# A change to a kernel

A Trainium2 kernel in raw Bass. Each change is traced through the code before it is run; then its result is given, and at the end why.

## The inputs

From the reference program:

~~~python
kernel_name = 'mk_hybrid_d1_jaxref_r8_f18a81'
~~~

The reference program's inputs, by name, type and shape:

~~~text
L0_attn_a_hidden_states: float32 [1, 2048, 256]
L0_attn_a_Wq_idx: float32 [256, 256]
L0_attn_a_bq_idx: float32 [256]
L0_attn_a_Wk_idx: float32 [256, 256]
L0_attn_a_bk_idx: float32 [256]
L0_attn_a_idx_w: float32 [4]
L0_attn_a_w_ctrl: float32 [256]
L0_attn_a_b_ctrl: float32 []
L0_attn_a_Wq: float32 [256, 3072]
L0_attn_a_W_dkv: float32 [256, 128]
L0_attn_a_kv_norm_w: float32 [64]
L0_attn_a_W_ukv: float32 [64, 4096]
L0_attn_a_Wo: float32 [2048, 256]
L0_attn_b_w_dkv: float32 [128, 256]
L0_attn_b_w_q: float32 [256, 256]
L0_attn_b_w_uk: float32 [256, 128]
L0_attn_b_w_uv: float32 [256, 128]
L0_attn_b_w_o: float32 [256, 256]
L0_ffn_gate_w: float32 [256, 8]
L0_ffn_w1: float32 [8, 256, 224]
L0_ffn_w2: float32 [8, 224, 256]
L0_ffn_w3: float32 [8, 256, 224]
L0_ffn_sw1: float32 [256, 224]
L0_ffn_sw2: float32 [224, 256]
L0_ffn_sw3: float32 [256, 224]
L0_ffn_expert_bias: float32 [8]
~~~

## The kernel

This version passes the check below. Parts that the changes do not touch are left out, as marked.

~~~python
import itertools
import math
from contextlib import ExitStack
import concourse.bass as bass
from concourse import mybir
F32 = mybir.dt.float32
F32R = mybir.dt.float32r
BF16 = mybir.dt.bfloat16
U32 = mybir.dt.uint32
I32 = mybir.dt.int32
ALU = mybir.AluOpType
ACT = mybir.ActivationFunctionType
AX = mybir.AxisListType
P = 128
S = 2048
D = 256
NT = S // P
KC = D // P
CH = 512
NCH = S // CH
LN_EPS = 1e-5
NEG = -1.0e9
HA, DN, DR, DV, RANK = 16, 128, 64, 128, 64
# ... lines 24 to 28 left out
HB = 16
DHB = D // HB
# ... lines 31 to 38 left out
E, HID, TOPK = 8, 224, 2
EE = E + 1
HH = HID // 2
SLOTS = TOPK * S // P + E - 1
# ... lines 43 to 63 left out
    def wait(self, back=0):
        self.eng.wait_ge(self.sem, self.n - back if back else self.n)
class Phase(ExitStack):
# ... lines 67 to 69 left out
    def sb(self, name, shape, dt=F32):
        return self.enter_context(self.nc.sbuf_tensor(f"{self.tag}_{name}", shape, dt))
    def sem(self, name):
        self.used.append(self.enter_context(self.nc.semaphore(f"{self.tag}_{name}")))
# ... lines 74 to 98 left out
def layernorm(nc, tag, x, xT, bank, ident, mean, rstd, keep=None, gate_w=None, gate_in=None, logits=None, load=None, stats=None):
    DEEP = 4
    with Phase(nc, tag) as phase:
        sb, sem = phase.sb, phase.sem
        known = stats is not None
        if not known:
            stats = sb("stats", [P, NT, 6])
# ... lines 106 to 122 left out
        with nc.Block() as block:
# ... lines 124 to 128 left out
            def _(dve):
                if not known:
                    with dve.Fori(0, NT // DEEP) as i:
                        for p in range(DEEP):
                            at = bass.ds(i * DEEP + p, 1)
                            nc.vector.bn_stats(stats[:, at, :], x[:, at, :]).then_inc(stats_done, 1)
# ... lines 135 to 156 left out
            def _(act):
                def keep_verdict(n):
# ... lines 159 to 161 left out
                    nc.scalar.activation(verdict[n % 2][:], bank[4 + n % 2][0:E, :], ACT.Copy).then_inc(judged_stored, 1)
                act.wait_ge(var_ready, 1)
                nc.scalar.activation(std[:], var[:], ACT.Sqrt).then_inc(std_ready, 1)
                for t in range(NT):
                    act.wait_ge(turned, t + 1)
                    nc.scalar.activation(xT[:, :, t * P:(t + 1) * P], bank[t % DEEP][:, 0:D].rearrange("p (c n) -> p c n", c=KC),
                                         ACT.Copy).then_inc(stored, 1)
# ... lines 169 to 207 left out
def index_mask(nc, arg, x, xT, psum, bank, const, mean, rstd, bias, bias_at, q_rows, q_stored, load_early):
    with Phase(nc, "ix") as phase:
# ... lines 210 to 317 left out
        spare = x[:].rearrange("p t d -> p (t d)")
# ... lines 319 to 341 left out
def index_scores(nc, tag, g, xT, psum, w_q, b_q, q_stack, k_stack, k_lo, q_alone, relu, weight, scores, high, low, q_stored):
# ... lines 343 to 350 left out
    with Phase(nc, tag) as phase:
# ... lines 352 to 361 left out
        def sums(u, h):
# ... lines 363 to 366 left out
        with nc.Block() as block:
# ... lines 368 to 420 left out
            def _(act):
# ... lines 422 to 430 left out
                for u in range(UNITS):
                    for h in range(HI):
# ... lines 433 to 435 left out
                        elif u:
                            act.wait_ge(summed, sums(u - 1, h))
                        nc.scalar.activation(relu[:, h, :], pair(h), ACT.Relu).then_inc(relu_done, 1)
                        if u % 2 and h == 1:
                            act.wait_ge(relu_done, u * HI + 1)
                            nc.scalar.activation(into(u), relu[:, 0, :], ACT.Copy, scale=weight[:, 0:1]).then_inc(weighed, 1)
# ... lines 442 to 444 left out
            def _(dve):
# ... lines 446 to 454 left out
                for u in range(UNITS):
                    for h in range(HI):
# ... lines 457 to 460 left out
                        else:
# ... lines 462 to 464 left out
                            else:
                                dve.wait_ge(summed, sums(u, h - 1))
# ... lines 467 to 470 left out
def index_threshold(nc, tag, g, arg, xT, bank, const, scores, kth, masked, junk_act, row, flag, aim, shift, places, best,
# ... lines 472 to 475 left out
    RING, OUT = 3, len(q_stored)
# ... lines 477 to 493 left out
    with Phase(nc, tag) as phase:
# ... lines 495 to 518 left out
        with nc.Block() as block:
            @block.sync
            def _(sp):
# ... lines 522 to 532 left out
                for n in range(2 * PAIRS):
                    t, i = divmod(n, 2)
                    sp.wait_ge(q_taken, n + 1)
                    sp.dma_start(q_rows[(2 * g + i) * NT + t], q_out[n % OUT][:]).then_inc(q_stored[n % OUT], 16)
# ... lines 537 to 560 left out
            def _(act):
                def heads_store():
                    act.wait_ge(absorbed, 2)
                    act.wait_ge(heads_in, KC * 16)
                    for c in range(KC):
                        nc.scalar.activation(heads_of(1, c), absorbed_of(1, c), ACT.Copy, scale=SCALE_A).then_inc(heads_ready, 1)
                def store_projected(n):
                    if n >= RING:
                        act.wait_ge(flipped, 2 * (n - RING) + 2)
                    for i in range(2):
                        act.wait_ge(projected, 2 * n + i + 1)
                        nc.scalar.activation(q_nat[n % RING][:, i * GH:(i + 1) * GH, :],
                                             project_bank[n % 2 * 2 + i].rearrange("p (h d) -> p h d", h=GH),
                                             ACT.Copy).then_inc(q_ready, 1)
                def store_flipped(n):
                    for i in range(2):
                        m = 2 * n + i
                        act.wait_ge(flipped, m + 1)
                        if m >= OUT:
                            act.wait_ge(q_stored[m % OUT], m // OUT * 16)
                        nc.scalar.activation(q_out[m % OUT][:], flip_bank[i], ACT.Copy).then_inc(q_taken, 1)
# ... lines 582 to 625 left out
            def _(pe):
# ... lines 627 to 654 left out
                nc.tensor.matmul(bank[7][:, 0:1], const["mean"][:], bad_row[:], start=True, stop=True).then_inc(summed, 1)
# ... lines 656 to 831 left out
def prepare_a(nc, arg, x, xT, bank, const, k_hi, k_lo, c_stack, w_out, nowhere, early, early_at, dkv_in, tables_in, uv_in, load_queries, q_stored):
    with Phase(nc, "pa") as phase:
# ... lines 834 to 862 left out
        with nc.Block() as block:
# ... lines 864 to 893 left out
                    last = nc.tensor.transpose(bank[t // 4][:, t % 4 * P:(t % 4 + 1) * P], keys[:, t, :], const["ident"][:])
# ... lines 895 to 909 left out
            def _(act):
                for n in range(4):
                    act.wait_ge(kv_done, n + 1)
                    nc.scalar.activation(raw[:, 4 * n:4 * n + 4, :], bank[n][:].rearrange("p (t n) -> p t n", t=4),
                                         ACT.Copy).then_inc(kv_stored, 1)
                act.wait_ge(ss_ready, 1)
                nc.scalar.activation(rms[:], ss[:], ACT.Sqrt).then_inc(rms_ready, 1)
                def keep(n):
                    act.wait_ge(absorbed, n + 1)
                    nc.scalar.activation(w_out[:, 2 * n:2 * n + 2, :], bank[4 + n % 4].rearrange("p (a n) -> p a n", a=2),
                                         ACT.Copy).then_inc(absorbed_stored, 1)
# ... lines 921 to 924 left out
                for n in range(4):
                    act.wait_ge(turned, n + 1)
                    nc.scalar.activation(k_hi[:, n * CH:(n + 1) * CH], bank[n][:], ACT.Copy).then_inc(hi_done, 1)
                nc.scalar.activation(c_stack[:, :, 0:RANK], keys[:, :, 0:RANK], ACT.Copy).then_inc(c_done, 1)
# ... lines 929 to 931 left out
                nc.scalar.activation(mean_c[:], bank[0][0:RANK, 0:P], ACT.Copy).then_inc(mean_stored, 1)
# ... lines 933 to 968 left out
def order_a(chunks, tri, ring, banks, sums):
# ... lines 970 to 976 left out
    for n, (t, h, c) in enumerate(units):
# ... lines 978 to 984 left out
        if end:
            long = (t % NT + 1) * P * 107 // 128
            put(act, ("exp", t, h), long + 290, long + 480, ("take", t, h, c), *([("invert", t - sums)] if t >= sums else []))
    blocks = [(t, j) for t in range(NT) for j in range(t + 1)]
    for n, (t, j) in enumerate(blocks):
# ... lines 990 to 994 left out
    for t in range(NT):
# ... lines 996 to 998 left out
        put(dve, ("invert", t), 100, 175, *([("exp", t, h) for h in range(GH)] if t else []),
            *([("take_out", t - sums, GH // 2 - 1)] if t >= sums else []))
# ... lines 1001 to 1007 left out
    while any(kind for engine in queue for kind in engine.values()):
        best = None
        for e, engine in enumerate(queue):
            for kind, steps in engine.items():
                if steps and all(one in done for one in steps[0][3]):
                    ready = max((done[one][0] + (same if done[one][1] == e else hop) for one in steps[0][3]), default=0)
# ... lines 1014 to 1017 left out
        order[e].append(step)
    return order
def attention_a(nc, arg, x, xT, bank, const, k_hi, k_lo, c_stack, bias, w_out, nowhere, q_rows, q_row, q_in, stats):
    NG = HA // GH
# ... lines 1022 to 1025 left out
    RING = 3
    OUTS = 2
    DEEP = len(q_row)
    SUMS = 4
    with Phase(nc, "aa") as phase:
# ... lines 1031 to 1035 left out
        pt_hi = [sb(f"pt_hi{n}", [P, GH * P], F32R) for n in range(RING)]
        pt_lo = [sb(f"pt_lo{n}", [P, GH * P], F32R) for n in range(RING)]
        out_t = sb("out_t", [P, GH * P])
        y_out = [sb(f"y_out{p}", [P, 2 * D]) for p in range(GH // 2)]
        chunk_max = [sb(f"chunk_max{p}", [P, GH, NCH]) for p in range(2)]
# ... lines 1041 to 1062 left out
        inv_done = sem("inv_done")
# ... lines 1064 to 1071 left out
        score_bank, turn_bank, out_bank = bank[0:2], bank[2:2 + RING], bank[5:5 + OUTS]
        y_bank = bank[7]
        pe_order, act_order, dve_order, pool_order = order_a(chunks, TB, RING, 2, SUMS)
# ... lines 1075 to 1081 left out
        with nc.Block() as block:
# ... lines 1083 to 1095 left out
            def _(pool):
# ... lines 1097 to 1100 left out
                def clear_empty(i, t):
# ... lines 1102 to 1110 left out
                    nc.gpsimd.tensor_tensor(inv[t % SUMS][:], inv[t % SUMS][:], filled[t % SUMS][:], ALU.mult).then_inc(inv_done, 1)
# ... lines 1112 to 1128 left out
                def before():
                    pool.sem_inc(q_lo_done, DEEP)
                    pool.sem_inc(x_added, 4 * GH)
                    pool.sem_inc(inv_done, SUMS)
# ... lines 1133 to 1136 left out
                def run(i, order):
                    for kind, t, *more in order:
                        if kind == "low_queries":
                            split_queries(*at(i, t))
                        elif kind == "clear":
                            clear_empty(i, t)
                        elif kind == "add":
# ... lines 1144 to 1146 left out
            def _(pe):
# ... lines 1148 to 1159 left out
                def turn(i, t, j):
# ... lines 1161 to 1164 left out
                    for h in range(GH):
                        last = nc.tensor.transpose(turn_bank[(TB[t] + j) % RING][:, h * P:(h + 1) * P],
                                                   prob[t % 2][h][:, j * P:(j + 1) * P], const["ident"][:])
                    last.then_inc(turned, 1)
                def weigh(i, t, j):
                    g, n = i * NT + t, i * TN + TB[t] + j
                    out, ring = out_bank[t % OUTS], (TB[t] + j) % RING
                    pe.wait_ge(pt_lo_done, n + 1 + RING)
# ... lines 1173 to 1178 left out
                def leave(i, t, pair):
# ... lines 1180 to 1182 left out
                    for h in range(2 * pair, 2 * pair + 2):
                        head = i * GH + h
                        last = nc.tensor.matmul(y_bank[:, h % 2 * D:(h % 2 + 1) * D], out_t[:, h * P:(h + 1) * P],
                                                w_out[:, head if isinstance(head, int) else bass.ds(head, 1), :],
                                                start=True, stop=True)
                    last.then_inc(y_ready, 1)
                def before():
                    pe.sem_inc(turned, TN)
                    pe.sem_inc(pv_done, RING)
# ... lines 1192 to 1195 left out
                def run(i, order):
                    for kind, t, *more in order:
                        if kind == "score":
                            score(*at(i, t), *more)
                        elif kind == "turn":
                            turn(i, t, *more)
                        elif kind == "weigh":
                            weigh(i, t, *more)
                        elif kind == "y":
# ... lines 1205 to 1207 left out
            def _(act):
                def split_queries(i, t):
                    act.wait_ge(q_in[t % DEEP], (i * (NT // DEEP) + t // DEEP + 1) * 16)
                    act.wait_ge(scores_ready, i * QN + (QB[t - 1] if t else QB[NT - 1] - QN) + QN)
                    nc.scalar.activation(q_hi[t % 2][:], q_row[t % DEEP][:], ACT.Copy).then_inc(q_hi_done, 1)
# ... lines 1213 to 1220 left out
                def split_turned(i, t, j):
# ... lines 1222 to 1224 left out
                    nc.scalar.activation(pt_hi[(TB[t] + j) % RING][:], turn_bank[(TB[t] + j) % RING], ACT.Copy).then_inc(pt_hi_done, 1)
                def keep(i, t):
                    g = i * NT + t
                    act.wait_ge(pv_done, i * TN + TB[t + 1] + RING)
                    act.wait_ge(y_ready, (g + 1) * (GH // 2))
                    nc.scalar.activation(out_t[:], out_bank[t % OUTS], ACT.Copy).then_inc(kept, 1)
                def take_out(i, t, pair):
# ... lines 1232 to 1234 left out
                    if pair == 0:
                        act.wait_ge(inv_done, g + 1 + SUMS)
                    for h in range(2 * pair, 2 * pair + 2):
                        half = slice(h % 2 * D, (h % 2 + 1) * D)
                        last = nc.scalar.activation(y_out[pair][:, half], y_bank[:, half], ACT.Copy,
# ... lines 1240 to 1248 left out
                def run(i, order):
                    for kind, t, *more in order:
                        if kind == "split":
                            split_queries(*at(i, t))
                        elif kind == "split_turned":
                            split_turned(i, t, *more)
                        elif kind == "exp":
                            exponentials(*at(i, t), *more)
                        elif kind == "keep":
                            keep(i, t)
                        elif kind == "take_out":
# ... lines 1260 to 1262 left out
            def _(dve):
                def take(i, t, h, c):
                    g, n = i * NT + t, i * QN + QB[t] + h * chunks[t] + c
                    w = min(CH, (t + 1) * P - c * CH)
                    if h == 0 and c == 0:
                        dve.wait_ge(inv_done, g + 1)
# ... lines 1269 to 1279 left out
                def split_turned(i, t, j):
                    n = i * TN + TB[t] + j
                    ring = (TB[t] + j) % RING
                    dve.wait_ge(pt_hi_done, n + 1)
                    nc.vector.tensor_tensor(pt_lo[ring][:], turn_bank[(TB[t] + j) % RING], pt_hi[ring][:].bitcast(F32),
                                            ALU.subtract).then_inc(pt_lo_done, 1)
                def invert(i, t):
# ... lines 1287 to 1289 left out
                    nc.vector.reciprocal(inv[t % SUMS][:], total[t % SUMS][:]).then_inc(total_turned, 1)
                def before():
                    dve.sem_inc(scores_out, 2)
                    dve.sem_inc(pt_lo_done, RING)
# ... lines 1294 to 1296 left out
                def run(i, order):
                    for kind, t, *more in order:
                        if kind == "take":
                            take(*at(i, t), *more)
                        elif kind == "low":
                            split_turned(i, t, *more)
                        elif kind == "invert":
                            invert(i, t)
                walk(dve, before, run, dve_order)
                for t in range(NT):
                    dve.wait_ge(x_added, ((NG - 1) * NT + t + 1) * GH + 4 * GH)
                    nc.vector.bn_stats(stats[:, t, :], x[:, t, :])
def prepare_b(nc, arg, xT, bank, weights, loaded, stash, q_stack, k_stack, zeroed, staged, stashed, same_in, after, halves, values):
    with Phase(nc, "pb") as phase:
# ... lines 1311 to 1328 left out
        RING = 4
        FIRST, FIRST_V = NCH, NCH + len(JOBS) * NCH
        ALL = FIRST_V + NT // 2
        with nc.Block() as block:
            @block.sync
            def _(sp):
# ... lines 1335 to 1338 left out
                for j, (name, m) in enumerate(JOBS[0:2]):
                    sp.wait_ge(lo_done, NCH * (j + 1))
                    stage_stacks(sp, (q_stack if name == "q" else k_stack)[0], name,
                                 lambda part, n: (hi, lo)[part == "lo"][j][n * 2 * DHB:(n + 1) * 2 * DHB, :].bitcast(F32),
# ... lines 1343 to 1346 left out
            def _(pool):
# ... lines 1348 to 1353 left out
                nc.gpsimd.memset(values[:, :, :, DHB:], 1.0).then_inc(ones_done, 1)
            @block.tensor
            def _(pe):
                pe.wait_ge(loaded, 4 * 16)
                for n in range(ALL):
                    if n >= RING:
                        pe.wait_ge(stored, n - RING + 1)
                    if FIRST <= n - RING < FIRST_V:
                        pe.wait_ge(lo_done, n - RING - FIRST + 1)
                    out = bank[n % RING]
# ... lines 1364 to 1367 left out
                    elif n < FIRST_V:
                        j, c = divmod(n - FIRST, NCH)
# ... lines 1370 to 1374 left out
                        else:
                            pe.wait_ge(stored, NCH)
# ... lines 1377 to 1385 left out
            def _(act):
                for n in range(ALL):
                    act.wait_ge(done, n + 1)
                    have = bank[n % RING][:]
                    if n < FIRST:
                        into, scale = c_kv[:, n * CH:(n + 1) * CH], 1.0
                    elif n < FIRST_V:
                        j, c = divmod(n - FIRST, NCH)
                        into, scale = hi[j][:, c * CH:(c + 1) * CH], SCALE_B if JOBS[j][0] == "q" else 1.0
                    else:
# ... lines 1396 to 1398 left out
                        into, scale = values[:, :, t:t + 2, 0:DHB].rearrange("p h t d -> p t h d"), 1.0
                        have = have.rearrange("p (t h d) -> p t h d", t=2, d=DHB)
                    nc.scalar.activation(into, have, ACT.Copy, scale=scale).then_inc(stored, 1)
            @block.vector
            def _(dve):
# ... lines 1404 to 1409 left out
                for n in range(FIRST, FIRST_V):
                    j, c = divmod(n - FIRST, NCH)
# ... lines 1412 to 1414 left out
                    nc.vector.scalar_tensor_tensor(out=lo[j][:, cols], in0=bank[n % RING][:], scalar=scale,
                                                   in1=hi[j][:, cols].bitcast(F32),
                                                   op0=ALU.mult, op1=ALU.subtract).then_inc(lo_done, 1)
        def store(sp):
            for j, (name, m) in enumerate(JOBS):
                rows = slice(0, P) if m else slice(GB * DHB, P)
# ... lines 1421 to 1424 left out
def stage_stacks(sp, stacks, name, source, staged):
    for n, stack in enumerate(stacks):
        for place, part in enumerate(("hi", "lo", "hi") if name == "q" else ("hi", "hi", "lo")):
            sp.dma_start(stack[place:P:4, :].bitcast(F32), source(part, n)).then_inc(staged, 16)
def stage_group(sp, g, stash, q_stack, k_stack, staged):
    for name, stacks in (("q", q_stack), ("k", k_stack)):
        stage_stacks(sp, stacks, name,
                     lambda part, n: stash[f"{name}_{part}"][(g * GB + 2 * n) * DHB:(g * GB + 2 * n + 2) * DHB, :], staged)
def same_rows(nc, same, q_stack, k_stack, same_in):
    for n in range(2):
        for half in range(2):
            for which, stack in enumerate((q_stack, k_stack)):
                for row, at in enumerate((R_ALIBI, R_MAX)):
                    nc.gpsimd.dma_start(stack[n][half * 64 + at:half * 64 + at + 1, :].bitcast(F32),
                                        same[row:row + 1, which, :]).then_inc(same_in, 16)
def attention_b(nc, arg, x, xT, psum, bank, const, store, stash, q_stack, k_stack, zeroed, staged, stashed, same_in, after, halves, values, stats):
    NG = HB // GB
    DEEP, LATE = 4, 5
# ... lines 1443 to 1448 stand in the diff
    EVENTS = [(g, c) for g in range(NG) for c in CHUNKS[g]]
    ENDS = [end - 1 for end in itertools.accumulate(4 * (c + 1) for g, c in EVENTS)]
    OWN = [e for e, (g, c) in enumerate(EVENTS) for _ in range(4 * (c + 1))]
    ALL = len(T_QUADS)
    NQ = ALL // NG
    def ahead(i):
        due = [(ALL - NQ, ALL - NQ + LEAD)] + [(ENDS[e] + 1, ENDS[e + 1] + 1 + LEAD - 4 * NCH)
                                               for e in range(len(EVENTS) - NCH, len(EVENTS) - 1)]
        for (at, have), (to, want) in zip(due, due[1:]):
# ... lines 1458 to 1460 left out
    def order():
        steps, turned = [], 0
        pieces = [("s", m, h) for m in range(ALL) for h in range(GB)]
        def turns(upto):
            nonlocal turned
            while turned < len(EVENTS) and GB * (ENDS[turned] + 1) <= upto:
                steps.append(("turn", turned))
                turned += 1
        for n in range(GB * LEAD):
            steps.append(pieces[n])
            if n % GB == GB - 1:
                turns(n + 1 - GB)
        for i in range(ALL + 3):
            fresh = pieces[ahead(i):ahead(i + 1)]
            for pair in ((0, 1), (3, 2)):
                if i < ALL:
                    steps += [("t", i, h) for h in pair]
                steps += fresh[:1]
                fresh = fresh[1:]
            if 1 <= i <= ALL:
                steps += [("weigh", i - 1, h) for h in range(GB)]
                if i - 1 in ENDS:
                    steps.append(("keep", ENDS.index(i - 1)))
            steps += fresh
# ... lines 1485 to 1503 stand in the diff
        w_out = sb("w_out", [P, KC, D])
        part_max = [sb(f"part_max{p}", [P, 4 * GB, NCH]) for p in range(2)]
        row_max = [sb(f"row_max{p}", [P, 4 * GB]) for p in range(2)]
        neg_max = [sb(f"neg_max{p}", [4 * GB, P], F32R) for p in range(2)]
        prob = [[sb(f"prob{p}{h}", [P, CH]) for h in range(GB)] for p in range(2)]
        o_rows = [sb(f"o_rows{p}", [P, CH]) for p in range(2)]
        o_sums = sb("o_sums", [P, NT, HB, DHB + 1])
        o = [xT[:, 0, p * D:(p + 1) * D] for p in range(DEEP)]
        o_t = [xT[:, 1, p * D:(p + 1) * D].rearrange("p (c n) -> p c n", c=KC) for p in range(DEEP)]
        same_loaded = sem("same_loaded")
        w_out_in = sem("w_out_in")
        s_ready = sem("s_ready")
        s_used = sem("s_used")
        max_ready = sem("max_ready")
        max_in = [sem(f"max_in{p}") for p in range(2)]
        t_ready = sem("t_ready")
        t_taken = sem("t_taken")
        pv_done = sem("pv_done")
        kept = sem("kept")
        inv_done = sem("inv_done")
        o_done = sem("o_done")
        o_turned = sem("o_turned")
        o_t_done = sem("o_t_done")
# ... lines 1527 to 1533 stand in the diff
            @block.sync
            def _(sp):
                store(sp)
                sp.wait_ge(stashed[3], 2 * 16)
                sp.dma_start(same[0:2, :, :], arg["b_same"]).then_inc(same_loaded, 16)
                sp.wait_ge(zeroed[1], 4)
                stage_group(sp, 1, stash, q_stack[1], k_stack[1], staged[1])
                sp.dma_start(w_out[:], arg["b_o_T"].rearrange("(c p) n -> p c n", p=P)).then_inc(w_out_in, 16)
# ... lines 1542 to 1545 left out
            def _(pool):
                def send(e):
                    g, c = EVENTS[e]
                    pool.wait_ge(t_taken, SLOT[("turn", e)] + 1)
# ... lines 1550 to 1563 left out
                for e in range(FIRST_EVENTS, len(EVENTS)):
                    send(e)
            @block.tensor
            def _(pe):
                def score(m, h):
                    g, t, part = S_QUADS[m]
                    w, piece = min(CH, (t + 1) * P - part * CH), PIECE[("s", m, h)]
                    out, at = s_bank[piece % PIECES], slice(base(h), base(h) + R_MAX)
# ... lines 1572 to 1574 left out
                        pe.wait_ge(same_in[g % 2], SAME_ROWS * 16)
                    if piece >= PIECES:
                        pe.wait_ge(s_used, piece - PIECES + 1)
                    diag = part == t // 4
                    if diag:
                        here = slice(base(h), base(h) + 64)
                        for a in range(2):
                            nc.tensor.matmul(out[:, w - P:w], halves[here, a, :], after[here, 0, a, :],
                                             start=a == 0, stop=False, skip_group_check=True)
# ... lines 1584 to 1593 stand in the diff
                    wait_home(slot)
                    nc.tensor.transpose(bank[HOME[slot]][0:4 * GB, 0:P], row_max[e % 2][:], const["ident"][:]).then_inc(t_ready, 1)
                def transposed_score(i, h):
                    g, c, kb = T_QUADS[i]
                    q0 = max(c * CH, kb * P)
                    w, slot = (c + 1) * CH - q0, SLOT[("t", i, h)]
                    out, at = bank[HOME[slot]], slice(base(h), base(h) + R_MAX + 1)
                    q, k = q_stack[g % 2][h // 2], k_stack[g % 2][h // 2]
                    if kb == 0 and h == 0:
                        e = OWN[i]
                        pe.wait_ge(max_in[e % 2], (e // 2 + 1) * GB * 16)
                    wait_home(slot)
# ... lines 1606 to 1613 left out
                def weigh(i, h):
# ... lines 1615 to 1617 left out
                    pe.wait_ge(t_taken, SLOT[("t", i, h)] + 1)
# ... lines 1619 to 1621 left out
                    last = nc.tensor.matmul(o_bank[32 * h:32 * h + DHB + 1, at:at + w], values[:, g * GB + h, kb, :],
                                            prob[i % 2][h][:, 0:w], start=kb == 0, stop=kb == 4 * c + 3,
                                            skip_group_check=True)
                    if h == GB - 1:
                        last.then_inc(pv_done, 1)
                def flip(e):
                    slot = SLOT[("flip", e)]
                    pe.wait_ge(kept, e + 1)
                    wait_home(slot)
                    for j in range(CH // P):
# ... lines 1632 to 1643 stand in the diff
                    if what[0] == "s":
                        score(*what[1:])
                    elif what[0] == "t":
                        transposed_score(*what[1:])
                    elif what[0] == "turn":
                        turn_max(what[1])
                    elif what[0] == "weigh":
# ... lines 1651 to 1670 stand in the diff
                    g, c, kb = T_QUADS[i]
                    w, slot = (c + 1) * CH - max(c * CH, kb * P), SLOT[("t", i, h)]
                    act.wait_ge(t_ready, slot + 1)
                    if i >= 2 and h == 0:
                        act.wait_ge(pv_done, i - 1)
                    nc.scalar.activation(prob[i % 2][h][:, 0:w], bank[HOME[slot]][:, 0:w], ACT.Exp).then_inc(t_taken, 1)
                def negate(e):
                    slot = SLOT[("turn", e)]
                    act.wait_ge(t_ready, slot + 1)
                    if e >= 2:
                        act.wait_ge(max_in[e % 2], e // 2 * GB * 16)
                    nc.scalar.activation(neg_max[e % 2][:], bank[HOME[slot]][0:4 * GB, 0:P], ACT.Copy,
                                         scale=-1.0).then_inc(t_taken, 1)
                def keep(e):
                    g, c = EVENTS[e]
                    act.wait_ge(pv_done, ENDS[e] + 1)
                    if e >= 2:
                        act.wait_ge(t_ready, SLOT[("flip", e - 2)] + 1)
                    nc.scalar.activation(o_rows[e % 2][:], o_bank, ACT.Copy).then_inc(kept, 1)
                def store_sums(e):
                    (g, c), slot = EVENTS[e], SLOT[("flip", e)]
                    act.wait_ge(t_ready, slot + 1)
# ... lines 1693 to 1698 stand in the diff
                for what in STEPS:
                    if what[0] == "t":
                        exponential(*what[1:])
                    elif what[0] == "turn":
                        negate(what[1])
                    elif what[0] == "keep":
# ... lines 1705 to 1716 stand in the diff
                    (g, t, part), piece = S_QUADS[m], PIECE[("s", m, h)]
                    at = 4 * h + t % 4
                    e = OWN[m]
                    w = min(CH, (t + 1) * P - part * CH)
                    dve.wait_ge(s_ready, piece + 1)
                    nc.vector.tensor_reduce(part_max[e % 2][:, at, part:part + 1], s_bank[piece % PIECES][:, 0:w],
                                            AX.X, ALU.max).then_inc(s_used, 1)
                    if m in ENDS and h == GB - 1:
                        dve.wait_ge(s_used, piece + 1)
                        if e >= 2:
                            dve.wait_ge(t_ready, SLOT[("turn", e - 2)] + 1)
                        nc.vector.tensor_reduce(row_max[e % 2][:], part_max[e % 2][:, :, 0:t // 4 + 1], AX.X,
                                                ALU.max).then_inc(max_ready, 1)
# ... lines 1730 to 1752 stand in the diff
    ALL = NT + SLOTS
    DEEP = 4
    CHUNK = 4
    BEHIND = 7
    AHEAD = 4
    COUNT_AFTER, INVERT_AFTER = 3, (11, 12)
    with Phase(nc, tag) as phase:
        sb, sem = phase.sb, phase.sem
        top = sb("top", [P, NT])
# ... lines 1762 to 1776 left out
        slot = sb("slot", [P, TOPK, NT])
# ... lines 1778 to 1818 left out
        up_bank, turn_bank, y_bank, flip_bank = bank[0:2], bank[2:4], bank[4:6], bank[6:8]
# ... lines 1820 to 1823 left out
        def routed_walk(step):
            for like in range(NT, ALL + 3):
                step(like // 4, like % 4, like)
        def there(like, lag, first=0, last=ALL):
            return first <= like - lag < last
        with nc.Block() as block:
# ... lines 1830 to 1866 left out
            def _(pe):
                owners = {}
                def know(first):
                    if first == NT:
                        pe.wait_ge(owners_known, 1)
                    last = min(first + AHEAD, ALL)
# ... lines 1873 to 1877 left out
                def count():
# ... lines 1879 to 1881 left out
                    nc.tensor.matmul(totals, const["mean"][:], chosen[:].rearrange("p t e -> p (t e)"),
# ... lines 1883 to 1890 left out
                def flip(i, n, tile):
                    pe.wait_ge(fetched[n], (i - NT // 4) * 16 + 16)
                    pe.wait_ge(xs_done, tile - NT + 1)
                    for c in range(KC):
                        last = nc.tensor.transpose(flip_bank[n % 2][:, c * P:(c + 1) * P], rows_in[n][:, c * P:(c + 1) * P],
                                                   const["ident"][:])
# ... lines 1897 to 1912 left out
                def turn(n, tile):
                    pe.wait_ge(h_done, tile + 1 + 2)
                    pe.wait_ge(h_t_done, tile + 1)
                    for c in range(2):
                        last = nc.tensor.transpose(turn_bank[n % 2][0:HH, c * P:(c + 1) * P],
                                                   h[n % 2][:, c * HH:(c + 1) * HH], const["ident"][:])
# ... lines 1919 to 1927 left out
                def step(i, n, like):
                    tile = i * 4 + n
                    if there(like, 0, NT):
                        flip(i, n, tile)
                    if there(like, 1):
                        up(n + 1, tile - 1, like - 1)
                    if like in range(NT, ALL, AHEAD):
# ... lines 1935 to 1952 left out
            def _(act):
                act.sem_inc(h_t_done, 2)
                def step(i, n, like):
                    tile = i * 4 + n
                    if there(like, 0, NT):
                        act.wait_ge(flipped, tile - NT + 1)
                        act.wait_ge(up_done, tile + 1)
                        nc.scalar.activation(xs[n % 2][:], flip_bank[n % 2][:, 0:D].rearrange("p (c n) -> p c n", c=KC),
                                             ACT.Copy).then_inc(xs_done, 1)
# ... lines 1962 to 1970 left out
                    if there(like, 2):
                        act.wait_ge(turned, tile - 2 + 1 + 2)
                        act.wait_ge(down_done, tile - 2 + 1)
                        nc.scalar.activation(h_t[n % 2][:], turn_bank[n % 2][0:HH, 0:2 * P].rearrange("p (c n) -> p c n", c=2),
                                             ACT.Copy).then_inc(h_t_done, 1)
# ... lines 1976 to 1982 left out
            def _(dve):
# ... lines 1984 to 2013 left out
                def find(m):
# ... lines 2015 to 2019 left out
                    step(reduce(slot[:, m, :], part[:], AX.X, ALU.add))
# ... lines 2021 to 2030 left out
                def lanes(m):
                    flat = [P, NT, P]
                    tensor(in_lane[:, m], lane[:].unsqueeze(1).to_broadcast(flat),
                           slot[:, m, :].unsqueeze(2).to_broadcast(flat), ALU.is_equal).then_inc(tagged_done, 1)
# ... lines 2035 to 2042 left out
                step(nc.vector.reciprocal(top[:], top[:]))
# ... lines 2044 to 2101 left out
                step(scalar(tile_of[:], slot[:], 1.0 / P, (0.5 - P / 2.0) / P, ALU.mult, ALU.add))
# ... lines 2103 to 2107 left out
                step(nc.vector.scalar_tensor_tensor(out=slot[:], in0=tile_of[:], scalar=-float(P), in1=slot[:],
# ... lines 2109 to 2143 left out
                for n in range(NT // CHUNK):
# ... lines 2145 to 2149 left out
                    if stats is not None:
                        dve.wait_ge(added, n + 1)
                        for t in range(n * CHUNK, (n + 1) * CHUNK):
                            nc.vector.bn_stats(stats[:, t, :], x[:, t, :])
def program(nc, arg, out):
    with ExitStack() as ctx:
        def sb(name, shape, dt=F32, scope=None):
            return (scope or ctx).enter_context(nc.sbuf_tensor(name, shape, dt))
        psum = ctx.enter_context(nc.psum_tensor("psum", [P, 8 * CH], F32))
        bank = [psum[:, n * CH:(n + 1) * CH] for n in range(8)]
        x = sb("x", [P, NT, D])
        xT = sb("xT", [P, KC, S])
        const = {"ident": sb("ident", [P, P]), "causal": sb("causal", [P, P], BF16), "mean": sb("mean", [P, P])}
        causal_wide = sb("causal_wide", [P, P])
        mean, rstd = sb("row_mean", [P, NT]), sb("row_rstd", [P, NT])
        stats = sb("stats", [P, NT, 6])
# ... lines 2166 to 2171 left out
        with nc.Block() as block:
            @block.sync
            def _(sp):
                sp.dma_start(x[:], arg["hidden"].rearrange("(t p) d -> p t d", p=P)).then_inc(x_in, 16)
                sp.dma_start(const["ident"][:], arg["ident"]).then_inc(x_in, 16)
# ... lines 2177 to 2179 left out
            def _(dve):
                nc.vector.memset(const["mean"][:], 1.0 / S)
                dve.wait_ge(x_in, 3 * 16)
                nc.vector.tensor_copy(const["causal"][:], causal_wide[:])
        with ExitStack() as a:
# ... lines 2185 to 2188 left out
            q_stored = [[ctx.enter_context(nc.semaphore(f"q_stored{g}{n}")) for n in range(4)] for g in range(NT // GT)]
# ... lines 2190 to 2203 left out
            index_mask(nc, arg, x, xT, psum, bank, const, mean, rstd, bias, bias_at, q_rows, q_stored, load_early)
# ... lines 2205 to 2212 left out
            w_out = sb("wa_out", [P, HA, D], F32, a)
            nowhere = sb("nowhere", [P, D], F32, a)
            prepare_a(nc, arg, x, xT, bank, const, k_hi, k_lo, c_stack, w_out, nowhere, early, early_at, dkv_in, tables_in, uv_in, load_queries, q_stored[-1])
# ... lines 2216 to 2257 left out
            after, halves = b.sb("after", [P, 2, 2, P], BF16), b.sb("halves", [P, 2, P], BF16)
# ... lines 2259 to 2321 left out
    after = np.stack([np.where(col > row, HIDE, 0.0), np.where(row > col, HIDE, 0.0)])
# ... lines 2323 to 2337 left out
~~~

## The check

Each version is built for the chip and then run in the instruction-level simulator with its race detector on. The run must end, and the outputs must be finite and agree with the reference within bounds. A version can fail by a data race, a semaphore race, a deadlock, NaN or inf, wrong values, a read of memory that it has not written, or a refusal by the build. The simulator fills memory that was never written with NaN and refuses most reads of bytes that still belong to an earlier tile.

## Change 1, to the kernel above

~~~diff
--- before.py
+++ after.py
@@ -1443,6 +1443,7 @@
     RING, PIECES = 4, 3
     LEAD = 19
     FIRST_EVENTS = 2
+    INSIDE = 6
     CHUNKS = [list(range(NCH))] * (NG - 1) + [list(range(NCH))[::-1]]
     T_QUADS = [(g, c, kb) for g in range(NG) for c in CHUNKS[g] for kb in range(4 * (c + 1))]
     S_QUADS = [(g, t, part) for g in range(NG) for c in CHUNKS[g] for t in range(4 * c, 4 * c + 4) for part in range(c + 1)]
@@ -1485,19 +1486,16 @@
             turns(ahead(i))
             if i - 2 in ENDS:
                 steps.append(("flip", ENDS.index(i - 2)))
-        return steps
+            if ALL - 3 <= i <= ALL:
+                steps.append(("out", i - ALL + 3))
+            if i == ALL:
+                steps += [("out", k) for k in range(4, INSIDE)]
+        return steps + [("out", k) for k in range(INSIDE, NT + 2)]
     STEPS = order()
     SLOT = {what: n for n, what in enumerate(w for w in STEPS if w[0] in ("t", "turn", "flip"))}
     PIECE = {what: n for n, what in enumerate(w for w in STEPS if w[0] == "s")}
     SLOTS_USED, PIECES_USED = len(SLOT), len(PIECE)
-    LAST_S = max(n for n, what in enumerate(STEPS) if what[0] == "s")
-    FREED = min(SLOT[what] for what in STEPS[LAST_S:] if what in SLOT)
-    HOME, LEFT, last_in = [], [], {}
-    for slot in range(SLOTS_USED):
-        home = PIECES + slot % RING if slot < FREED else (slot - FREED) % (PIECES + RING)
-        HOME.append(home)
-        LEFT.append(last_in.get(home, -1) + 1)
-        last_in[home] = slot
+    HOME = [PIECES + slot % RING for slot in range(SLOTS_USED)]
     with Phase(nc, "ab") as phase:
         sb, sem = phase.sb, phase.sem
         same = xT
@@ -1527,7 +1525,13 @@
         out_done = sem("out_done")
         x_done = sem("x_done")
         s_bank, o_bank = bank[0:PIECES], bank[7]
-        turn_bank, out_bank = bank[0:DEEP], bank[DEEP:2 * DEEP]
+        spare = [n for n in range(PIECES, PIECES + RING) if n != HOME[SLOT[("flip", len(EVENTS) - 1)]]]
+        TURN = [0 if k < INSIDE else (0, spare[0], spare[1])[k % 3] for k in range(NT)]
+        OUT = [1 + k % 2 if k < INSIDE else (1, 2, spare[2])[k % 3] for k in range(NT)]
+        turn_bank, out_bank = [bank[n][:, 0:D] for n in TURN], [bank[n][:, 0:D] for n in OUT]
+        def left(homes, k):
+            return max([j + 1 for j in range(k) if homes[j] == homes[k]], default=0)
+        TILES = [t for c in CHUNKS[-1] for t in range(4 * c, 4 * c + 4)]
         def base(h):
             return h % 2 * 64
         with nc.Block() as block:
@@ -1584,10 +1588,8 @@
                     nc.tensor.matmul(out[:, 0:w], q[at, t * P:(t + 1) * P], k[at, part * CH:part * CH + w],
                                      start=not diag, stop=True, skip_group_check=True).then_inc(s_ready, 1)
                 def wait_home(slot):
-                    if slot == FREED:
-                        pe.wait_ge(s_used, PIECES_USED)
-                    if LEFT[slot]:
-                        pe.wait_ge(t_taken, LEFT[slot])
+                    if slot >= RING:
+                        pe.wait_ge(t_taken, slot - RING + 1)
                 def turn_max(e):
                     slot = SLOT[("turn", e)]
                     pe.wait_ge(max_ready, e + 1)
@@ -1632,12 +1634,23 @@
                         last = nc.tensor.transpose(bank[HOME[slot]][:, j * P:(j + 1) * P], o_rows[e % 2][:, j * P:(j + 1) * P],
                                                    const["ident"][:])
                     last.then_inc(t_ready, 1)
-                def out_tile(t):
-                    pe.wait_ge(o_t_done, t + 1)
-                    if t >= DEEP:
-                        pe.wait_ge(x_done, t - DEEP + 1)
+                def turn_out(k):
+                    if k == 0:
+                        pe.wait_ge(w_out_in, 16)
+                        pe.wait_ge(s_used, PIECES_USED)
+                    pe.wait_ge(o_done, k + 1)
+                    if left(TURN, k):
+                        pe.wait_ge(o_t_done, left(TURN, k))
                     for c in range(KC):
-                        last = nc.tensor.matmul(out_bank[t % DEEP][:, 0:D], o_t[t % DEEP][:, c, :], w_out[:, c, :],
+                        last = nc.tensor.transpose(turn_bank[k][:, c * P:(c + 1) * P],
+                                                   o[k % DEEP][:, c * P:(c + 1) * P], const["ident"][:])
+                    last.then_inc(o_turned, 1)
+                def project_out(k):
+                    pe.wait_ge(o_t_done, k + 1)
+                    if left(OUT, k):
+                        pe.wait_ge(x_done, left(OUT, k))
+                    for c in range(KC):
+                        last = nc.tensor.matmul(out_bank[k], o_t[k % DEEP][:, c, :], w_out[:, c, :],
                                                 start=c == 0, stop=c == KC - 1)
                     last.then_inc(out_done, 1)
                 for what in STEPS:
@@ -1651,20 +1664,11 @@
                         weigh(*what[1:])
                     elif what[0] == "flip":
                         flip(what[1])
-                pe.wait_ge(w_out_in, 16)
-                pe.wait_ge(t_taken, SLOTS_USED)
-                pe.wait_ge(s_used, PIECES_USED)
-                for t in range(NT + 2):
-                    if t < NT:
-                        pe.wait_ge(o_done, t + 1)
-                        if t >= DEEP:
-                            pe.wait_ge(o_t_done, t - DEEP + 1)
-                        for c in range(KC):
-                            last = nc.tensor.transpose(turn_bank[t % DEEP][:, c * P:(c + 1) * P],
-                                                       o[t % DEEP][:, c * P:(c + 1) * P], const["ident"][:])
-                        last.then_inc(o_turned, 1)
-                    if t >= 2:
-                        out_tile(t - 2)
+                    elif what[0] == "out":
+                        if what[1] < NT:
+                            turn_out(what[1])
+                        if what[1] >= 2:
+                            project_out(what[1] - 2)
             @block.scalar
             def _(act):
                 def exponential(i, h):
@@ -1693,6 +1697,12 @@
                     nc.scalar.activation(o_sums[:, 4 * c:4 * c + 4, g * GB:(g + 1) * GB, :],
                                          bank[HOME[slot]].rearrange("p (j h d) -> p j h d", h=GB, d=32)[:, :, :, 0:DHB + 1],
                                          ACT.Copy).then_inc(t_taken, 1)
+                def keep_turned(k):
+                    act.wait_ge(o_turned, k + 1)
+                    if k >= DEEP:
+                        act.wait_ge(out_done, k - DEEP + 1)
+                    nc.scalar.activation(o_t[k % DEEP], turn_bank[k].rearrange("p (c n) -> p c n", c=KC),
+                                         ACT.Copy).then_inc(o_t_done, 1)
                 act.wait_ge(staged[0], STAGE * 16)
                 for early in range(2):
                     act.wait_ge(stashed[early], 2 * 16)
@@ -1705,12 +1715,8 @@
                         keep(what[1])
                     elif what[0] == "flip":
                         store_sums(what[1])
-                for t in range(NT):
-                    act.wait_ge(o_turned, t + 1)
-                    if t >= DEEP:
-                        act.wait_ge(out_done, t - DEEP + 1)
-                    nc.scalar.activation(o_t[t % DEEP], turn_bank[t % DEEP][:, 0:D].rearrange("p (c n) -> p c n", c=KC),
-                                         ACT.Copy).then_inc(o_t_done, 1)
+                    elif what[0] == "out" and what[1] < NT:
+                        keep_turned(what[1])
             @block.vector
             def _(dve):
                 def maxima(m, h):
@@ -1730,23 +1736,27 @@
                 for what in STEPS:
                     if what[0] == "s":
                         maxima(*what[1:])
-                dve.wait_ge(t_taken, SLOTS_USED)
-                nc.vector.reciprocal(o_sums[:, :, :, DHB:], o_sums[:, :, :, DHB:]).then_inc(inv_done, 1)
-                dve.wait_ge(inv_done, 1)
-                for t in range(NT + LATE + 1):
-                    p = t % DEEP
-                    if LATE <= t < NT + LATE:
-                        dve.wait_ge(out_done, t - LATE + 1)
-                        nc.vector.tensor_tensor(x[:, t - LATE, :], x[:, t - LATE, :], out_bank[(t - LATE) % DEEP][:, 0:D],
-                                                ALU.add).then_inc(x_done, 1)
-                    if t < NT:
-                        if t >= DEEP:
-                            dve.wait_ge(o_turned, t - DEEP + 1)
+                for k in range(NT + LATE + 1):
+                    p = k % DEEP
+                    if LATE <= k < NT + LATE:
+                        t = TILES[k - LATE]
+                        dve.wait_ge(out_done, k - LATE + 1)
+                        nc.vector.tensor_tensor(x[:, t, :], x[:, t, :], out_bank[k - LATE], ALU.add).then_inc(x_done, 1)
+                    if k < NT:
+                        t = TILES[k]
+                        if k % 4 == 0:
+                            sums = o_sums[:, t:t + 4, :, DHB:]
+                            dve.wait_ge(t_taken, SLOT[("flip", len(EVENTS) - NCH + k // 4)] + 1)
+                            nc.vector.reciprocal(sums, sums).then_inc(inv_done, 1)
+                            dve.wait_ge(inv_done, k // 4 + 1)
+                        if k >= DEEP:
+                            dve.wait_ge(o_turned, k - DEEP + 1)
                         nc.vector.tensor_tensor(o[p].rearrange("p (h d) -> p h d", d=DHB), o_sums[:, t, :, 0:DHB],
                                                 o_sums[:, t, :, DHB:].to_broadcast([P, HB, DHB]), ALU.mult).then_inc(o_done, 1)
-                    if t > LATE:
-                        dve.wait_ge(x_done, t - LATE)
-                        nc.vector.bn_stats(stats[:, t - LATE - 1, :], x[:, t - LATE - 1, :])
+                    if k > LATE:
+                        t = TILES[k - LATE - 1]
+                        dve.wait_ge(x_done, k - LATE)
+                        nc.vector.bn_stats(stats[:, t, :], x[:, t, :])
 def experts(nc, tag, x, xT, xn, bank, const, router, w13, w2, shared_in, routed_in, rows, done, store=None, stats=None):
     gate_w, prior, before, number, lane, code, trash = (router[name] for name in (
         "gate_w", "prior", "before", "number", "lane", "code", "trash"))
~~~

### Trace

1. Hunks, in order.
   - `INSIDE = 6` is added.
   - `order()` emits `("out", k)` steps for k = 0..17.
   - `FREED`, `LEFT` and the seven-bank `HOME` go; `HOME` is now banks 3..6 in a ring of 4.
   - `TURN`, `OUT`, `left` and `TILES` choose PSUM banks and x tiles for the output stage.
   - `wait_home` waits on `t_taken` at slot-3.
   - PE: `turn_out`/`project_out` replace the tail loop. ACT: `keep_turned` moves into the step walk. DVE: the reciprocal is split per chunk, and tiles go in `TILES` order.

2. Numbers. GB*NG = HB = 16 and the 4*GB and 32*h layouts give GB = 4, so NG = 4. The last group runs chunks 3,2,1,0 with 16,12,8,4 quads, a group has 40 quads, and ALL = 160. The last ENDS are 135, 147, 155, 159, so flips 12..15 fall at i = 137, 149, 157, 161. Outs 0,1,2 come at i = 157,158,159. Outs 3,4,5 come at 160, and 6..17 follow flip 15, which is the last slot.

3. Does an out step stand before a score piece? `turn_out(0)` waits for `s_used >= PIECES_USED`, so a later "s" step on PE would hang. `due` ends with (148, 159) and (156, 163). The target passes 160 quads at about i = 150, and turn 15 must precede quad 156 in any case, which needs all maxima. The body of `ahead` is partly left out, but the printed end points put every "s" before i = 157.

4. Ring of four. `wait_home(slot)` requires `t_taken >= slot-3`, that is, slot-4 has been taken, and slot-4 is the previous tenant of `PIECES + slot % RING`. PE at i writes the four tiles of quad i after exps of quad i-1. Those wait `pv_done >= i-2`, the weighing of quad i-3, which PE issued at i-2. There is no cycle. A turn or flip slot shifts the phase by one, and ACT walks the same STEPS for "t", "turn" and "flip", so the counts stay aligned.

5. Banks for k < 6. TURN is 0 and OUT alternates 1, 2. These are score banks, last read by DVE; `pe.wait_ge(s_used, PIECES_USED)` covers all three, since the later matmuls follow it on PE. No transposed score uses banks 0..2 now, so dropping the `t_taken, SLOTS_USED` wait costs nothing there.

6. Banks for k >= 6. The three spares are banks 3..6 without flip 15's bank. `turn_out(7)` first writes `spare[0]`, with `left(TURN, 7) = 0`, so no explicit wait stands there. Can ACT still be reading that bank? The tenants are the last three tiles of quad 159. At i = 160 PE ran `weigh(159, h)` with `pe.wait_ge(t_taken, SLOT[("t", i, h)] + 1)` for all four h, so those reads finished. The same holds for `spare[1]` (k = 8) and `spare[2]` (`project_out(8)`). Flip 15's own bank is never reused. The Trainium skill's PSUM page makes any two engines on one bank and quadrant a collision; these waits separate them.

7. Reuse inside the stage.
   - TURN: k = 1 waits `o_t_done >= 1`, k = 6 waits 6, k = 9 (bank 0 again, last j = 6) waits 7, k = 10 (spare[0], j = 7) waits 8. Each is ACT's copy out of that bank.
   - OUT: k = 2 waits `x_done >= 1`, k = 6 (bank 1, j = 4) waits 5, k = 8 none, k = 9 waits 7, k = 15 (j = 12) waits 13. Both semaphores count in k order, so the values name the right readers.

8. Can these waits deadlock against DVE order? DVE iteration k does add(k-5), then mul k, then bn_stats.
   - `project_out(2)` at out 4 needs add(0), in iteration 5. Mul 4 needs `o_turned >= 1`, and add(0) needs `out_done >= 1` from out 2. Both precede it.
   - `project_out(3)` at out 5 needs add(1), iteration 6, after mul 5 (`o_turned >= 2`) and `out_done >= 2` from out 3. Met.
   - `project_out(6)` at out 8 needs add(4), iteration 9, after the reciprocal at k = 8 (flip 14, taken at i = 157) and `out_done >= 5` from out 6. Met.
   - Steady state: `project_out(k)` at out k+2 needs add(k-3) in iteration k+2, hence `out_done >= k-2` from out k-1. Met.
   - Iteration 12 waits for flip 15. PE and ACT reach flip 15 after out 5, which requires only DVE iteration 6.
   - Outs 16 and 17 carry only projects 14 and 15; DVE ends with k = 21, add(15) at 20 and bn_stats(15) at 21.

9. ACT blocking. `keep_turned(0)` at i = 157 stalls ACT until `o_turned >= 1`. PE needs only `o_done >= 1` and `w_out_in` for it; DVE needs all maxima plus flip 12. Nothing there waits for a later ACT step. At i = 160 PE's `weigh(159)` needs exps placed before ACT's out 3, and out 2 is already matched.

10. The split reciprocal. At k = 0,4,8,12, `TILES[k]` = 12, 8, 4, 0, and flips 12..15 carry chunks 3,2,1,0. The wait on that flip's slot in `t_taken` also covers groups 0..2 of the chunk, with smaller slots. ScalarE's queue is strict FIFO by the Trainium skill's PSUM page, and the counts come from one engine. ACT's later `o_sums` writes touch other tiles only. `inv_done >= k//4+1` orders the reciprocal before the multiplies; it operates in place on equal access patterns.

11. Aliases. `o` and `o_t` lie in `xT`, which also held `same`. DVE now writes `o[0]` earlier, while the last transposed scores still run. Does anything still read `same`? Its readers are the row DMAs counted by `same_in`; PE waits for them before scores, and DVE comes after all `s_ready`. The condition around that wait is left out, but scores of both parities are long past. `w_out` is a tensor of its own.

12. Ring buffers. Mul k waits `o_turned >= k-3` before reusing `o[k%4]`; `keep_turned(k)` waits `out_done >= k-3` before reusing `o_t[k%4]`. `project_out(k)` waits `o_t_done >= k+1`. x add and bn_stats use the same `TILES` entry, ordered by `x_done`. Each matmul pair starts with c == 0 in a bank with no other open group.

13. Forecast. No fault stands. The riskiest access is the unguarded first write of `turn_out(7)` into a spare bank, closed by `weigh`'s `pe.wait_ge(t_taken, SLOT[("t", i, h)] + 1)`. The residual doubt is the unseen part of `ahead`. The version should pass.

Verdict before the run: it passes the check (chance of passing: 88 in 100).

### Result

The version passed the check.

## Why change 1 passed

A near version failed with a data race:

~~~text
PsumBankConflict: PSUM bank conflict (core 0): DVE READ(psum) and the earlier PE WRITE(psum) both use PSUM bank 0, partitions 0-31, and nothing orders them: the earlier instruction is PE instruction #10172 and engine DVE is only synchronized with PE instructions through #10166.
Prior Instruction I-25799 :  PE Matmult out=[dt.float32@psum_set+128:[[4096, 128], [1, 128]]] in=[dt.float32@ident_set:[[128, 128], [1, 128]], dt.float32@xT_set+896:[[4096, 128], [1, 128]]] start_tensor_calc=True stop_tensor_calc=True is_transpose=True tile_size=(128, 128) tile_position=(0, 0)  update:S[ab_o_turned]++1
[cut]
~~~

From that version to this one (the hunks that bear on the fault; 3 others are left out):

~~~diff
--- before.py
+++ after.py
@@ -1525,6 +1526,10 @@
         x_done = sem("x_done")
         s_bank, o_bank = bank[0:PIECES], bank[7]
-        turn_bank = [bank[n][:, 0:D] for n in range(PIECES)]
-        out_bank = [bank[n][:, D:2 * D] for n in range(PIECES)]
+        spare = [n for n in range(PIECES, PIECES + RING) if n != HOME[SLOT[("flip", len(EVENTS) - 1)]]]
+        TURN = [0 if k < INSIDE else (0, spare[0], spare[1])[k % 3] for k in range(NT)]
+        OUT = [1 + k % 2 if k < INSIDE else (1, 2, spare[2])[k % 3] for k in range(NT)]
+        turn_bank, out_bank = [bank[n][:, 0:D] for n in TURN], [bank[n][:, 0:D] for n in OUT]
+        def left(homes, k):
+            return max([j + 1 for j in range(k) if homes[j] == homes[k]], default=0)
         TILES = [t for c in CHUNKS[-1] for t in range(4 * c, 4 * c + 4)]
         def base(h):
@@ -1635,16 +1640,16 @@
                         pe.wait_ge(s_used, PIECES_USED)
                     pe.wait_ge(o_done, k + 1)
-                    if k >= PIECES:
-                        pe.wait_ge(o_t_done, k - PIECES + 1)
+                    if left(TURN, k):
+                        pe.wait_ge(o_t_done, left(TURN, k))
                     for c in range(KC):
-                        last = nc.tensor.transpose(turn_bank[k % PIECES][:, c * P:(c + 1) * P],
+                        last = nc.tensor.transpose(turn_bank[k][:, c * P:(c + 1) * P],
                                                    o[k % DEEP][:, c * P:(c + 1) * P], const["ident"][:])
                     last.then_inc(o_turned, 1)
                 def project_out(k):
                     pe.wait_ge(o_t_done, k + 1)
-                    if k >= PIECES:
-                        pe.wait_ge(x_done, k - PIECES + 1)
+                    if left(OUT, k):
+                        pe.wait_ge(x_done, left(OUT, k))
                     for c in range(KC):
-                        last = nc.tensor.matmul(out_bank[k % PIECES], o_t[k % DEEP][:, c, :], w_out[:, c, :],
+                        last = nc.tensor.matmul(out_bank[k], o_t[k % DEEP][:, c, :], w_out[:, c, :],
                                                 start=c == 0, stop=c == KC - 1)
                     last.then_inc(out_done, 1)
@@ -1737,5 +1742,5 @@
                         t = TILES[k - LATE]
                         dve.wait_ge(out_done, k - LATE + 1)
-                        nc.vector.tensor_tensor(x[:, t, :], x[:, t, :], out_bank[(k - LATE) % PIECES], ALU.add).then_inc(x_done, 1)
+                        nc.vector.tensor_tensor(x[:, t, :], x[:, t, :], out_bank[k - LATE], ALU.add).then_inc(x_done, 1)
                     if k < NT:
                         t = TILES[k]
~~~

The place most easily broken is the output stage, where PE transposes tile k while DVE still adds an earlier projected tile.

In the near version `turn_bank` and `out_bank` were the two halves of the same banks 0..2. `turn_out(3)` waited for `o_t_done`, which only shows that ACT had emptied bank 0's first half. Nothing made it wait for DVE's read of the second half.

The message fits that pair. The write is at PSUM offset 128 with input `xT_set+896`, which is the c = 1 transpose of `o[3]`, in bank 0. PE #10172 lies six past #10166. In the step order of the passing version that equals four `weigh` matmuls and two transposes after `project_out(0)`, whose `out_done` the DVE add awaits; the near version's own `order()` is not shown. The DVE instruction is cut, so its identity is likely.

Here `TURN` uses bank 0, `spare[0]` and `spare[1]`, while `OUT` uses banks 1, 2 and `spare[2]`: disjoint sets. The kernel before the change was also disjoint, with `bank[0:DEEP]` and `bank[DEEP:2 * DEEP]`. Reuse within a set is closed by `left(TURN, k)` on `o_t_done` and `left(OUT, k)` on `x_done`.

The rule comes from the message and the Trainium skill's PSUM page alike: two engines on one bank and quadrant collide even at different columns.

On a chip. No chip run of this version is shown, and a pass in the simulator leaves that open.

The trace in hindsight. The forecast was right. Steps 5 to 7 decided it, by listing the banks and the reuse waits. The "only" in step 9 leaves out the wait of `turn_out(0)` on `s_used`, which `o_done >= 1` already implies because DVE multiplies after all its maxima. The trace never says outright that `TURN` and `OUT` share no bank; step 7 checks reuse only inside each list, although the near version broke across the lists. The recount holds: flips at 137, 149, 157 and 161, and `left` values 6, 7, 8 and 5, 7, 13. Step 3 rests partly on the left-out body of `ahead`, and step 11 on the unseen call and condition around `same_in`. The pass settles both doubts for the simulator.

To carry over. When PSUM banks are reassigned between two pipelined stages, check per bank that each access, reads included, is ordered after every other engine's earlier access to any column of it, or that the stages' banks are disjoint; a wait on one half's reader does not by itself cover a different engine's read of the other half.
